# A change to a kernel

A Trainium2 kernel in raw Bass. Each change is traced through the code before it is run; then its result is given, and at the end why.

## The inputs

From the reference program:

~~~python
kernel_name = 'mk_perceiver_d4_seqx_r4_c803b6'
~~~

The reference program's inputs, by name, type and shape:

~~~text
x: float32 [2, 256, 256]
ctx_1024: float32 [2, 4096, 256]
L0_xattn_Wk: float32 [256, 256]
L0_xattn_Wv: float32 [256, 256]
L0_xattn_bv: float32 [256]
L0_xattn_Wq: float32 [256, 256]
L0_xattn_bq: float32 [256]
L0_xattn_Wo: float32 [256, 256]
L0_xattn_bo: float32 [256]
L0_attn_Wq: float32 [256, 256]
L0_attn_bq: float32 [256]
L0_attn_Wk: float32 [256, 256]
L0_attn_bk: float32 [256]
L0_attn_Wv: float32 [256, 256]
L0_attn_bv: float32 [256]
L0_attn_dist_emb: float32 [1023, 16]
L0_ffn_w_router: float32 [256, 8]
L0_ffn_w_up: float32 [7, 256, 1024]
L0_ffn_w_gate: float32 [7, 256, 1024]
L0_ffn_w_down: float32 [7, 1024, 256]
L0_ffn_ws_up: float32 [256, 1024]
L0_ffn_ws_gate: float32 [256, 1024]
L0_ffn_ws_down: float32 [1024, 256]
L1_xattn_ln_m_g: float32 [256]
L1_xattn_ln_m_b: float32 [256]
L1_xattn_ln_l_g: float32 [256]
L1_xattn_ln_l_b: float32 [256]
L1_xattn_Wq: float32 [256, 1024]
L1_xattn_Wkv: float32 [256, 2048]
L1_xattn_Wout: float32 [1024, 256]
L1_attn_Wq: float32 [256, 256]
L1_attn_Wk: float32 [256, 256]
L1_attn_Wv: float32 [256, 256]
L1_attn_Wo: float32 [256, 256]
L1_attn_Wbet: float32 [256, 16]
L1_attn_Wf: float32 [256, 16]
L1_attn_norm_w: float32 [256]
L1_ffn_Wg: float32 [256, 8]
L1_ffn_bg: float32 [8]
L1_ffn_W1: float32 [8, 256, 1024]
L1_ffn_b1: float32 [8, 1024]
L1_ffn_W2: float32 [8, 1024, 256]
L1_ffn_b2: float32 [8, 256]
L2_xattn_Wq: float32 [256, 256]
L2_xattn_bq: float32 [256]
L2_xattn_Wk: float32 [256, 256]
L2_xattn_bk: float32 [256]
L2_xattn_Wv: float32 [256, 256]
L2_xattn_bv: float32 [256]
L2_xattn_Wo: float32 [256, 256]
L2_xattn_bo: float32 [256]
L2_attn_ln1_g: float32 [256]
L2_attn_ln1_b: float32 [256]
L2_attn_Wqkv: float32 [256, 768]
L2_attn_bqkv: float32 [768]
L2_attn_Wo: float32 [256, 256]
L2_attn_bo: float32 [256]
L2_attn_ln2_g: float32 [256]
L2_attn_ln2_b: float32 [256]
L2_attn_W1: float32 [256, 1024]
L2_attn_b1: float32 [1024]
L2_attn_W2: float32 [1024, 256]
L2_attn_b2: float32 [256]
L2_ffn_expert_embeddings: float32 [8, 256]
L2_ffn_first_linear: float32 [8, 512, 256]
L2_ffn_second_linear: float32 [8, 256, 512]
L3_xattn_Wq: float32 [256, 256]
L3_xattn_bq: float32 [256]
L3_xattn_Wk: float32 [256, 256]
L3_xattn_bk: float32 [256]
L3_xattn_Wv: float32 [256, 256]
L3_xattn_bv: float32 [256]
L3_xattn_Wo: float32 [256, 256]
L3_xattn_bo: float32 [256]
L3_attn_W_in: float32 [1024, 256]
L3_attn_conv_w: float32 [512, 4]
L3_attn_conv_b: float32 [512]
L3_attn_W_x: float32 [96, 512]
L3_attn_W_dt: float32 [512, 64]
L3_attn_b_dt: float32 [512]
L3_attn_A_log: float32 [512, 16]
L3_attn_D_param: float32 [512]
L3_attn_W_out: float32 [256, 512]
L3_ffn_gate_w: float32 [16, 256]
L3_ffn_ws_in: float32 [256, 256]
L3_ffn_vs_in: float32 [256, 256]
L3_ffn_ws_out: float32 [256, 256]
L3_ffn_e_win: float32 [16, 256, 128]
L3_ffn_e_vin: float32 [16, 256, 128]
L3_ffn_e_wout: float32 [16, 128, 256]
~~~

## The kernel

This version passes the check below. Parts that the changes do not touch are left out, as marked.

~~~python
import itertools
from contextlib import ExitStack, contextmanager
import numpy as np
import concourse.bass as bass
from concourse import mybir
ALU = mybir.AluOpType
ACT = mybir.ActivationFunctionType
F32 = mybir.dt.float32
BF16 = mybir.dt.bfloat16
U32 = mybir.dt.uint32
AX = mybir.AxisListType.X
P = 128
B = 2
S = 256
# ... lines 15 to 20 left out
NH = 16
@contextmanager
def stage(nc, *names, also=()):
# ... lines 24 to 35 left out
class Tensors:
# ... lines 37 to 43 left out
        return self.held.enter_context(self.nc.sbuf_tensor(name, shape, dt))
    def sem(self, name):
# ... lines 46 to 52 stand in the diff
        mv = t.sb(name + "_mv", [P, TT, 2])
# ... lines 54 to 59 stand in the diff
            gb = t.sb(name + "_gb", [P, 2, KC])
            @block.sync
            def _(sp):
                sp.dma_start(gb[:, 0, :], gain).then_inc(load, 16)
                sp.dma_start(gb[:, 1, :], shift).then_inc(load, 16)
                if fetch is not None:
                    fetch(sp)
        elif fetch is not None:
            @block.sync
            def _(sp):
                fetch(sp)
        @block.vector
        def _(dve):
            for i in range(TT):
                nc.vector.bn_stats(stats[:, i, :], src[:, i, :]).then_inc(stats_done, 1)
# ... lines 75 to 78 left out
            nc.vector.tensor_scalar(std[:, :], mv[:, :, 1], eps, None, ALU.add).then_inc(var_done, 1)
# ... lines 80 to 82 left out
            for i in range(TT):
                nc.vector.tensor_scalar(dst[:, i, :], src[:, i, :], mv[:, i, 0:1], rstd[:, i:i + 1],
# ... lines 85 to 96 stand in the diff
            nc.scalar.activation(std[:, :], std[:, :], ACT.Sqrt).then_inc(std_done, 1)
            if gain is not None:
                act.wait_ge(load, 32)
            if dstT is not None:
                for half in range(2):
                    act.wait_ge(turned, HT * (half + 1))
                    for c in range(KC):
                        o, i = dstT[:, c, half * HT * P:(half + 1) * HT * P], flip[:, half, c, 0:HT * P]
                        if gain is not None:
# ... lines 106 to 108 left out
def projection_ahead(t, name, d, w, chunks=KC, bias=None):
# ... lines 110 to 112 left out
    def issue(sp):
# ... lines 114 to 116 left out
    held.issue = issue
    return held
def transpose_tokens(nc, k, src, dst, name, chunks=KC):
# ... lines 120 to 122 left out
        def _(pe):
            turn_chunks(nc, k, pe, src, flip, chunks, turned, copied)
        @block.scalar
        def _(act):
            copy_chunks(nc, act, flip, dst, chunks, turned, copied)
# ... lines 128 to 136 left out
def copy_chunks(nc, act, flip, dst, chunks, turned, copied):
    for c in range(chunks):
        act.wait_ge(turned, c + 1)
        nc.scalar.copy(dst[:, c, :], flip[:, c % 2, :]).then_inc(copied, 1)
def project_tokens(nc, k, src, w, name, chunks=KC, bias=None, held=None):
# ... lines 142 to 151 left out
            def _(sp):
                sp.dma_start(wt[:, :, :], w).then_inc(load, 16)
                if bias is not None:
                    sp.dma_start(br[:, :], bias).then_inc(load, 16)
# ... lines 156 to 170 left out
        def _(act):
            copy_chunks(nc, act, flip, srcT, chunks, turned, copied)
        @block.vector
        def _(dve):
            if bias is not None:
                dve.wait_ge(here, loads)
                nc.vector.tensor_tensor(k.X[:, :, :], k.X[:, :, :], br[:, :].unsqueeze(1).broadcast_to([P, TT, D]), ALU.add).then_inc(summed, 1)
                dve.wait_ge(summed, 1)
            for i in range(TT):
                dve.wait_ge(mm, i + 1)
                nc.vector.tensor_tensor(k.X[:, i, :], out[:, i, 0:D], k.X[:, i, :], ALU.add)
# ... lines 182 to 189 left out
            def _(sp):
                sp.dma_start(wt[:, :, :], w).then_inc(load, 16)
                if bias is not None:
                    sp.dma_start(br[:, :], bias).then_inc(load, 16)
        @block.tensor
        def _(pe):
            pe.wait_ge(here, loads)
            for i in range(TT):
                for c in range(chunks):
                    m = nc.tensor.matmul(out[:, i, 0:D], srcT[:, c, i * P:(i + 1) * P], wt[:, c, :],
                                         start=(c == 0), stop=(c == chunks - 1))
                m.then_inc(mm, 1)
# ... lines 202 to 212 left out
def context_attention_one_head(nc, k, d):
# ... lines 214 to 220 left out
    with Tensors(nc) as t:
# ... lines 222 to 235 left out
        with Tensors(nc) as u:
# ... lines 237 to 240 left out
            wo = u.sb("l0_wo", [P, KC, D])
# ... lines 242 to 245 left out
            def fetch(sp):
# ... lines 247 to 264 left out
                def _(sp):
                    fetch_more(sp)
# ... lines 267 to 285 left out
                def _(pool):
                    nc.gpsimd.memset(V1[:, :, D:D + 1], 1.0)
                    for j in range(1, NB, 2):
                        pool.wait_ge(loads[j // (NB // 4)], 16)
                        nc.gpsimd.tensor_copy(cTb[:, :, j * 512:(j + 1) * 512], cT[:, 0, :, j * 512:(j + 1) * 512])
# ... lines 291 to 357 left out
            def _(pool):
                pool.wait_ge(peaks, NP)
                for j in range(NB):
                    pool.wait_ge(loads[j // (NB // 4)], 32)
                    nc.gpsimd.tensor_copy(cTb[:, :, j * 512:(j + 1) * 512], cT[:, 1, :, j * 512:(j + 1) * 512]).then_inc(casts, 1)
# ... lines 363 to 522 left out
            def _(act):
                for c in range(KC):
                    act.wait_ge(turned, c + 1)
                    nc.scalar.copy(OT[:, c, :], flip[:, c, :]).then_inc(copied, 1)
            @block.vector
            def _(dve):
                nc.vector.tensor_tensor(k.X[:, :, :], k.X[:, :, :], bvo[:, :].unsqueeze(1).broadcast_to([P, TT, D]), ALU.add).then_inc(summed, 1)
                dve.wait_ge(summed, 1)
                for i in range(TT):
                    dve.wait_ge(mm, i + 1)
                    nc.vector.tensor_tensor(k.X[:, i, :], out[:, i, 0:D], k.X[:, i, :], ALU.add)
def linear_T(nc, k, srcT, dstT, w, name, bias=None, out_chunks=KC, in_chunks=KC):
# ... lines 535 to 537 left out
        ps = t.ps(name + "_ps", [P, 2, T])
        loads = 16 + 16 * (bias is not None)
        @block.sync
        def _(sp):
            sp.dma_start(wt[:, :, :], w).then_inc(load, 16)
            if bias is not None:
                sp.dma_start(bt[:, :], bias).then_inc(load, 16)
        @block.tensor
        def _(pe):
            pe.wait_ge(load, loads)
            for m in range(out_chunks):
                if m >= 2:
                    pe.wait_ge(ev, m - 1)
                for c in range(in_chunks):
                    i = nc.tensor.matmul(ps[:, m % 2, :], wt[:, c, m * P:(m + 1) * P], srcT[:, c, :],
                                         start=(c == 0), stop=(c == in_chunks - 1))
                i.then_inc(mm, 1)
        @block.scalar
        def _(act):
            act.wait_ge(load, loads)
            for m in range(out_chunks):
                act.wait_ge(mm, m + 1)
                if bias is not None:
                    nc.scalar.activation(dstT[:, m, :], ps[:, m % 2, :], ACT.Identity, bias=bt[:, m:m + 1]).then_inc(ev, 1)
                else:
                    nc.scalar.copy(dstT[:, m, :], ps[:, m % 2, :]).then_inc(ev, 1)
# ... lines 564 to 601 left out
    N = len(mine)
    TILES = KC * N
    def with_values(q):
        return sum(b for b, _, _ in mine[:q])
# ... lines 606 to 642 left out
        def products(pe, weights=()):
# ... lines 644 to 706 left out
def narrow_attention(nc, k, d, pre, KPd, Vd, OT):
# ... lines 708 to 723 left out
    with Tensors(nc) as u, stage(nc, *[pre + "_" + n for n in names]) as (block, *sems):
# ... lines 725 to 747 left out
        pss = u.ps(pre + "_pss", [P, 4, 512])
        psm = u.ps(pre + "_psm", [P, 3, 512])
        pso = u.ps(pre + "_pso", [P, 512])
# ... lines 751 to 814 left out
        def _(pool):
            nc.gpsimd.memset(vst[:, :, :, :, hd:VW], 1.0).then_inc(ones_in, 1)
            pool.wait_ge(ones_in, 1)
            nc.gpsimd.memset(KS[ONE:ONE + 1, 0, :, :], 1.0).then_inc(ones_rows, 1)
            pool.wait_ge(ones_rows, 1)
            nc.gpsimd.memset(KS[ONE:ONE + 1, 1, :, :], 1.0).then_inc(ones_rows, 1)
        @block.tensor
        def _(pe):
# ... lines 823 to 843 left out
            def picked(i):
# ... lines 845 to 849 left out
                nc.tensor.matmul(pss[:, 2 + i % 2, :], pick[:, 2 * (y % 2) + h, :], qp[:, 0, y // 2, :], start=True, stop=True).then_inc(sel_mm, 1)
# ... lines 851 to 861 left out
            def denominators(n):
# ... lines 863 to 865 left out
                nc.tensor.matmul(psm[:, x % 3, 0:S], sel[:, :], OT[:, y, b * S:(b + 1) * S], start=True, stop=True).then_inc(turn, 1)
# ... lines 867 to 891 left out
            def first_values(n, h):
# ... lines 893 to 898 left out
                for c in range(KC):
                    kt = 2 * r + h
                    i = nc.tensor.matmul(pss[:, 2 + n % 2, h * D:(h + 1) * D], cT[:, j % CRING, c, kt * P:(kt + 1) * P], wv[:, c, :],
# ... lines 902 to 907 stand in the diff
                    i = nc.tensor.matmul(pss[:, m, :], w[:, c, m * P:(m + 1) * P], k.NT[:, c, :], start=(c == 0), stop=(c == KC - 1),
                                         skip_group_check=True)
                i.then_inc(q_mm, 1)
            for part in range(2):
                for m in range(KC):
                    pe.wait_ge(q_act, KC * part + m + 1)
                    nc.tensor.matmul(pss[:, m, :], k.less[:, :], qp[:, part, m, :], start=False, stop=True,
                                     skip_group_check=True).then_inc((part1, part2)[part], 1)
# ... lines 916 to 949 left out
                        average(n - 1, STEPS - 1)
# ... lines 951 to 956 stand in the diff
            for part in range(3):
                for m in range(KC):
                    act.wait_ge((q_mm, part1, part2)[part], m + 1)
                    nc.scalar.activation(qp[:, part, m, :], pss[:, m, :], ACT.Identity, bias=bias[:, m:m + 1]).then_inc(q_act, 1)
            for i in range(2, 2 * NU):
                act.wait_ge(sel_mm, i + 1)
                nc.scalar.copy(QM[:, i // 2, i % 2, :], pss[:, 2 + i % 2, :]).then_inc(masked_more, 1)
            act.wait_ge(ones_in, 1)
            for n in range(NV):
# ... lines 966 to 969 left out
                nc.scalar.copy(vst[:, j % SRING, 2 * r:2 * r + 2, :, 0:hd],
                               pss[:, 2 + n % 2, :].rearrange("p (t h e) -> p t h e", t=2, h=NH)).then_inc(v_ev, 1)
            for a in range(UNITS * STEPS):
# ... lines 973 to 975 left out
                nc.scalar.activation(pr[:, a % RING, :, :].rearrange("p h q -> p (h q)"),
                                     pss[:, 2 * (a % 2):2 * (a % 2) + 2, :].rearrange("p x q -> p (x q)"), ACT.Exp, scale=SCALE).then_inc(exps, 1)
        @block.vector
        def _(dve):
# ... lines 980 to 989 left out
            def read_peaks(n, first, last):
                for i in range(first, last):
                    j, qt, h = peak_of(i)
                    x = written()
                    nc.vector.reduce_max(pk[:, n % 2, h * QT + qt, j:j + 1], psm[:, x % 3, :], AX).then_inc(turn_read, 1)
# ... lines 995 to 997 left out
            def take_rows(n):
                b, h0 = n // NU, n % NU * UH
                for e in range(2):
# ... lines 1001 to 1003 left out
                    nc.vector.tensor_copy(QS[ONE:ONE + 1, h0 + 2 * e:h0 + 2 * e + 2, b * S:(b + 1) * S],
                                          psm[ONE:ONE + 1, x % 3, :].rearrange("p (h q) -> p h q", h=2)).then_inc(turn_read, 1)
            def copy_out(n):
                b, y = divmod(n, NU)
                dve.wait_ge(averaged, STEPS * (n + 1))
                nc.vector.tensor_copy(OT[:, y, b * S:(b + 1) * S], pso[:, 0:S]).then_inc(o_copied, 1)
# ... lines 1010 to 1038 left out
def cross16(nc, k, d, pre):
    KPd, Vd = k.keys[pre], k.values[pre]
    with Tensors(nc) as t:
        wo = projection_ahead(t, pre + "p", d, pre + "_wo4", chunks=KC * 2, bias=pre + "_bo")
# ... lines 1043 to 1065 left out
def latent_attention(nc, k, d, pre, OT):
# ... lines 1067 to 1079 left out
    with Tensors(nc) as t:
# ... lines 1081 to 1088 left out
            def _(pool):
                nc.gpsimd.memset(mrow[:, :, :, :], 0.0)
        with nc.Fori(0, B) as b:
            with Tensors(nc) as u, stage(nc, *[pre + "_" + n for n in names]) as (block, *sems):
# ... lines 1093 to 1104 left out
                pss = u.ps(pre + "_pss", [P, 4, 512])
                psm = u.ps(pre + "_psm", [P, 2, 512])
                pso = u.ps(pre + "_pso", [P, 512])
                pst = u.ps(pre + "_pst", [P, 512])
# ... lines 1109 to 1154 left out
                def _(pe):
# ... lines 1156 to 1259 left out
                    def denominators(g, n):
# ... lines 1261 to 1266 left out
                        for e in range(2):
                            for h in range(2):
# ... lines 1269 to 1274 stand in the diff
                            if g == 0 or n >= 2:
                                tile(g, n)
# ... lines 1277 to 1296 left out
                            tile(g + 1, 1)
# ... lines 1298 to 1303 stand in the diff
                        act.wait_ge(tile_mm, TILES * g + n + 1)
                        if n < NK:
                            m, j = divmod(n, NB)
                            o, w_ = NQ[j]
                            i = nc.scalar.copy(K[:, m, o:o + w_], pss[:, n % 2, 0:w_])
                        else:
                            r = n - NK
                            i = nc.scalar.copy(V[:, 2 * r:2 * r + 2, :, :].rearrange("p t h e -> p (t h e)"), pss[:, n % 2, :])
                        i.then_inc(tile_ev, 1)
                    for g in range(GROUPS):
                        for n in range(TILES):
                            evict(g, n)
                        for a in range(ALL):
# ... lines 1317 to 1323 left out
                            nc.scalar.activation(pr[:, A % RING, :, :, :].rearrange("p h e q -> p (h e q)"),
                                                 pss[:, x:x + 2, :].rearrange("p h n -> p (h n)"), ACT.Exp, scale=SCALE).then_inc(exps, 1)
                @block.vector
                def _(dve):
# ... lines 1328 to 1332 left out
                    def take_queries(g):
                        dve.wait_ge(q_mm, g + 1)
                        for m in range(KC):
                            nc.vector.tensor_copy(Q[:, g % 2, m, :], psm[:, 0, m * S:(m + 1) * S]).then_inc(q_ev, 1)
                            nc.vector.tensor_copy(Qb[:, g % 2, m, :], psm[:, 0, m * S:(m + 1) * S]).then_inc(q_ev, 1)
# ... lines 1338 to 1348 left out
                    def take_rows(g, m):
                        dve.wait_ge(rows, KC * g + m + 1)
                        for h in range(2):
                            row = slice(64 * h, 64 * h + 1)
                            nc.vector.tensor_copy(mrow[row, m, :, :], pst[row, 0:S].unsqueeze(1).broadcast_to([1, 2, S])).then_inc(row_in, 1)
# ... lines 1354 to 1386 left out
                        normalize(g, 1)
# ... lines 1388 to 1394 stand in the diff
        project_residual(nc, k, OT, None, "L1p", chunks=NH * HD64 // P, held=wo)
# ... lines 1396 to 1403 left out
def experts(nc, k, pieces, name, n_experts, chunks, body, kind, weights, b1=None):
    gated = kind == "swiglu"
    NIN = 2 if gated else 1
# ... lines 1407 to 1409 left out
    NR = 2
    with nc.Fori(0, n_experts // body) as it, Tensors(nc) as t:
        with stage(nc, *[name + f"_load{i}" for i in range(PIECES)], name + "_w", name + "_in", name + "_act", name + "_hid",
# ... lines 1413 to 1420 left out
            pin = t.ps(name + "_pin", [P, NR, NIN, T])
# ... lines 1422 to 1431 left out
            def _(sp):
                if b1 is not None:
                    sp.dma_start(bt[:, :], b1[it]).then_inc(w_here, 16)
                for p in range(PIECES):
                    sp.dma_start(wt[:, p, :], pieces[it * PIECES + p]).then_inc(loads[p], 16)
            @block.gpsimd
            def _(pool):
# ... lines 1439 to 1444 stand in the diff
                            pe.wait_ge(loads[s // 2], 16)
                        if s >= NR:
                            pe.wait_ge(hid_done, s - NR + 1)
                        for part in range(NIN):
                            for c in range(KC):
                                m = nc.tensor.matmul(pin[:, s % NR, part, :], w_in(s, part, c), k.NT[:, c, :],
# ... lines 1451 to 1463 left out
            def _(act):
                if b1 is not None:
                    act.wait_ge(w_here, 17)
                for s in range(STEPS):
                    act.wait_ge(in_done, s + 1)
                    if gated:
                        if s >= 2:
                            act.wait_ge(hid_done, s - 1)
                        nc.scalar.activation(g_act[:, s % 2, :], pin[:, s % NR, 1, :], ACT.Silu).then_inc(act_done, 1)
                    else:
# ... lines 1474 to 1481 left out
                        else:
                            nc.scalar.activation(hT[:, s % 3, :], pin[:, s % NR, 0, :], ACT.Relu).then_inc(hid_done, 1)
            @block.vector
            def _(dve):
# ... lines 1486 to 1492 left out
                for s in range(STEPS):
                    if gated:
# ... lines 1495 to 1497 left out
                        nc.vector.tensor_tensor(hT[:, s % 3, :], pin[:, s % NR, 0, :], g_act[:, s % 2, :], ALU.mult).then_inc(hid_done, 1)
# ... lines 1499 to 1506 left out
def route(nc, k, d, name, E, kind, W, capacity=0, pos=None, loaded=None, held=None):
    K2 = kind in ("capacity_slots", "capacity_tokens")
    with Tensors(nc) as t, stage(nc, name + "_load", name + "_mm", name + "_chain", name + "_act", name + "_shifted", name + "_choices", also=() if held is None else (held.here,)) as (
# ... lines 1510 to 1519 left out
        kp = t.sb(name + "_kp", [P, TT, 2, E])
# ... lines 1521 to 1526 stand in the diff
        def _(pe):
            pe.wait_ge(here, LOADS)
            for i in range(TT):
# ... lines 1530 to 1535 stand in the diff
                    slots = oh[:, j, 0:2, :] if kind == "capacity_slots" else oh[:, j, 2:3, :]
                    return slots.rearrange("p a e -> p (a e)")
                for i in range(TT):
                    terms = [(pc[:, i, 0:CW], loaded.tri, chosen(i))] + [(pc[:, i, 0:CW], k.ones, chosen(j)) for j in range(i)]
                    if kind == "capacity_slots":
                        terms += [(pc[:, i, E:2 * E], k.ones, oh[:, j, 0, :]) for j in range(TT)]
# ... lines 1542 to 1547 stand in the diff
                act.wait_ge(mm, 1)
                nc.scalar.activation(lg[:, :, :], ps[:, :, :], ACT.Sigmoid).then_inc(act_done, 1)
            else:
                act.wait_ge(shifted, 1)
                nc.scalar.activation(ex[:, :, :], ex[:, :, :], ACT.Exp).then_inc(act_done, 1)
# ... lines 1553 to 1631 left out
def layer0_ff(nc, k, d):
# ... lines 1633 to 1637 left out
    xs = nc.dram_tensor("f0_slots", (SLOTS + T, D), F32, kind="Internal").ap()
    ys = nc.dram_tensor("f0_outputs", (SLOTS, D), F32, kind="Internal").ap()
    with Tensors(nc) as t:
        wr = t.sb(name + "_wr", [P, KC, E])
        tri = t.sb(name + "_tri", [P, P])
        dump = t.sb(name + "_dump", [P, TT])
        zeros = t.sb(name + "_zeros", [P, MT * D])
# ... lines 1645 to 1651 stand in the diff
            @block.sync
            def _(sp):
                sp.dma_start(wr[:, :, :], d["f0r_wr"]).then_inc(small, 16)
                sp.dma_start(tri[:, :], d["tri_below"]).then_inc(small, 16)
                sp.dma_start(dump[:, :], d["f0_dump"]).then_inc(small, 16)
                for p in range(PER):
                    sp.dma_start(ws[:, p, :], d["f0_pieces"][(E - 1) * PER + p]).then_inc(s_here[p], 16)
                sp.wait_ge(zeroed, 1)
                sp.dma_start(xs[0:SLOTS].rearrange("(p j) f -> p (j f)", j=MT), zeros[:, :]).then_inc(cleared, 16)
# ... lines 1661 to 1663 left out
        with stage(nc, *[name + "_" + n for n in names], also=(small, cleared, k.moved, k.back, *s_here)) as (block, *sems):
# ... lines 1665 to 1695 left out
            pin = t.ps(name + "_pin", [P, 2, 2, 512])
            py = t.ps(name + "_py", [P, 2, 512])
# ... lines 1698 to 1706 left out
            def _(sp):
                def weights(j):
# ... lines 1709 to 1726 left out
            def _(pool):
                pool.wait_ge(cleared, 16)
                pool.wait_ge(slots, 1)
                for i in range(TT):
                    pool.indirect_dma_start(xs, bass.IndirectOffsetOnAxis(to_slot[:, i:i + 1], 0), k.N[:, i, :], None).then_inc(moved, 16)
                pool.wait_ge(y_out, 16 * MT)
                for i in range(TT):
                    pool.indirect_dma_start(Z[:, i, :], None, ys, bass.IndirectOffsetOnAxis(of_slot[:, i:i + 1], 0)).then_inc(back, 16)
            @block.tensor
            def _(pe):
# ... lines 1737 to 1789 left out
                    for n, (left, j) in enumerate([(tri, i)] + [(k.ones, j) for j in range(i)]):
                        m = nc.tensor.matmul(pr[:, (TT + i) * E:(TT + i + 1) * E], left[:, :], oh[:, j, :], start=(n == 0), stop=(n == i))
# ... lines 1792 to 1797 stand in the diff
                    shared_down(i)
                turn(0)
# ... lines 1800 to 1809 left out
            def _(act):
                def shared(s):
# ... lines 1812 to 1814 left out
                    nc.scalar.activation(g_act[:, s % 2, :], pin[:, s % 2, 1, :], ACT.Silu).then_inc(s_act, 1)
# ... lines 1816 to 1825 left out
                for q in range(2 * MT):
# ... lines 1827 to 1829 left out
                    nc.scalar.activation(g_act[:, q % 2, :], pin[:, q % 2, 1, :], ACT.Silu).then_inc(t_act, 1)
# ... lines 1831 to 1833 left out
            def _(dve):
# ... lines 1835 to 1839 left out
                def shared(s):
                    dve.wait_ge(s_act, s + 1)
                    nc.vector.tensor_tensor(hS[:, s, :], pin[:, s % 2, 0, :], g_act[:, s % 2, :], ALU.mult).then_inc(s_hid, 1)
# ... lines 1843 to 1901 left out
def slot_loads(nc, t, d, name, E, kind):
# ... lines 1903 to 1908 left out
    def issue(sp):
# ... lines 1910 to 1913 left out
    loaded.issue = issue
    return loaded
def layer1_ff(nc, k, d):
# ... lines 1917 to 1923 left out
    with Tensors(nc) as t:
# ... lines 1925 to 1938 left out
            def _(sp):
                loaded.issue(sp)
                sp.dma_start(bt[:, :], d["f1_b1"]).then_inc(small, 16)
                sp.dma_start(iota[:, :], d["slot_iota"]).then_inc(small, 16)
                load_expert(sp, 0)
# ... lines 1944 to 1946 left out
        with stage(nc, *[name + "_" + n for n in names], also=(loaded.here, *pieces, small, biased)) as (block, *sems):
            (marked, weighted, gath, gath_act, gath_dve, up_mm, gelu, down_mm, tail_mm, y_ev, turned, turn_ev, out_mm) = sems
            G = t.sb(name + "_G", [P, TT, E, CW])
            GL = t.sb(name + "_GL", [P, TT, E, TAIL])
# ... lines 1951 to 1953 left out
            pin = t.ps(name + "_pin", [P, 2, 512])
# ... lines 1955 to 1963 left out
            def _(sp):
                for e in range(1, RING):
                    load_expert(sp, e)
                sp.dma_start(Y[:, E:KT, :], d["f1_b2"]).then_inc(biased, 16)
                for e in range(RING, E):
                    sp.wait_ge(tail_mm, 1)
                    load_expert(sp, e)
            @block.gpsimd
            def _(pool):
                for n, (e0, e1) in enumerate(GROUPS):
                    pool.wait_ge(gath, KC * (n + 1))
                    nc.gpsimd.tensor_tensor(GL[:, :, e0:e1, :], G[:, :, e0:e1, P:CW],
                                            W[:, :, e0:e1].unsqueeze(3).broadcast_to([P, TT, e1 - e0, TAIL]), ALU.mult).then_inc(weighted, 1)
                    nc.gpsimd.tensor_tensor(G[:, :, e0:e1, 0:P], G[:, :, e0:e1, 0:P],
                                            W[:, :, e0:e1].unsqueeze(3).broadcast_to([P, TT, e1 - e0, P]), ALU.mult).then_inc(weighted, 1)
                pool.wait_ge(weighted, 2 * len(GROUPS))
                nc.gpsimd.tensor_copy(GL[:, :, :, CAP - P], W[:, :, :]).then_inc(weighted, 1)
# ... lines 1981 to 2124 left out
def layer2_ff(nc, k, d):
# ... lines 2126 to 2128 left out
    with Tensors(nc) as t:
# ... lines 2130 to 2141 left out
            def _(sp):
                loaded.issue(sp)
                sp.dma_start(iota[:, :], d["slot_iota"][:, 0:CAP]).then_inc(small, 16)
                load_expert(sp, 0)
# ... lines 2146 to 2148 left out
        with stage(nc, *[name + "_" + n for n in names], also=(loaded.here, *pieces, small)) as (block, *sems):
            (marked, weighted, gath, gath_act, gath_dve, up_mm, hid, down_mm, y_ev, turned, turn_ev, out_mm) = sems
            G = t.sb(name + "_G", [P, TT, E, CAP])
# ... lines 2152 to 2160 left out
            def _(sp):
                for e in range(1, E):
                    load_expert(sp, e)
            @block.gpsimd
            def _(pool):
                pool.wait_ge(marked, 1)
                nc.gpsimd.tensor_tensor(GW[:, :, :, :], G[:, :, :, :], W[:, :, :].unsqueeze(3).broadcast_to([P, TT, E, CAP]),
                                        ALU.mult).then_inc(weighted, 1)
# ... lines 2169 to 2262 left out
        e, _, h = ins[0].shape
# ... lines 2264 to 2298 left out
    held.loads = q_load, k_load, v_load = [t.sem(pre + "_" + n + "_load") for n in "qkv"]
# ... lines 2300 to 2306 left out
    held.issue = issue
    return held
def latent_projections(nc, k, d, pre, held, qT, kT, V, fetch=None):
# ... lines 2310 to 2317 left out
            def _(sp):
                fetch(sp)
# ... lines 2320 to 2334 left out
        def _(act):
            for n, dst in enumerate((qT, kT)):
                act.wait_ge(loads[n], 32)
                for m in range(KC):
                    act.wait_ge(qk_mm, n * KC + m + 1)
                    nc.scalar.activation(dst[:, m, :], psT[:, n * KC + m, :], ACT.Identity, bias=bqk[:, n, m:m + 1])
        @block.vector
        def _(dve):
            nc.vector.memset(V[:, :, D:D + HD16], 0.0)
            dve.wait_ge(v_load, 32)
            for i in range(TT):
                dve.wait_ge(v_mm, i + 1)
                nc.vector.tensor_tensor(V[:, i, 0:D], psv[:, i, 0:D], bv[:, :], ALU.add)
def attention_tables(t, d, pre, relative):
# ... lines 2349 to 2351 left out
    def issue(sp):
        sp.dma_start(held.mask[:, :], d["mask16"]).then_inc(held.here, 16)
        sp.dma_start(held.table[:, :, :], d["rel_emb" if relative else "causal"]).then_inc(held.here, 16)
    held.issue = issue
    return held
def self_attention(nc, k, d, pre, held, qT, kT, V, O, relative):
    hd, HPC, RW = HD16, P // HD16, 3 * P
    N = B * NH
    PAIRS = N // 2
    MR = 12 if relative else N
    LAG = 4 if relative else 0
# ... lines 2363 to 2368 left out
    with Tensors(nc) as u:
        names = "masked scaled_keys rel_dve rel_act rel out0 out1 out2 out3 add0 add1 add2 add3 add4 add5 add6 add7 scored summed peak expd turned pT_done av evicted flipped chain scaled added".split()
        with stage(nc, *[pre + "_" + n for n in names], also=(held.here,)) as (block, *sems):
# ... lines 2372 to 2394 left out
            pss = u.ps(pre + "_pss", [P, 2, QT, S])
            pst = u.ps(pre + "_pst", [P, 2, QT, QT, P])
            pso = u.ps(pre + "_pso", [P, 2, 512])
            psr = u.ps(pre + "_psr", [P, 2, 512])
# ... lines 2399 to 2438 left out
            def _(pe):
# ... lines 2440 to 2460 left out
                def flip(f):
# ... lines 2462 to 2464 left out
                    for qt in range(QT):
                        m = nc.tensor.transpose(pso[:, 1, qt * P:(qt + 1) * P], avs[:, qt * P:(qt + 1) * P], k.ident[:, :])
                    m.then_inc(flipped, 1)
                def products(p, x):
# ... lines 2469 to 2474 stand in the diff
                    for r in range(2):
                        part = slice(64 * r, 64 * r + 64)
                        nc.tensor.matmul(psr[:, r, 0:RW], (qz, kz)[side][part, (2 * p + r) % MR, i * P:(i + 1) * P],
                                         emb[part, side, P * (1 - i):P * (1 - i) + RW], start=True, stop=True).then_inc(rel, 1)
                def scores(p):
                    b, _, c, _ = where(2 * p)
                    if relative:
# ... lines 2482 to 2489 left out
                    for qt in range(QT):
                        for r in range(2):
                            part = slice(64 * r, 64 * r + 64)
                            m = nc.tensor.matmul(pss[:, r, qt, :], qz[part, (2 * p + r) % MR, qt * P:(qt + 1) * P], keys[part, c, b * S:(b + 1) * S],
                                                 start=(qt == 0), stop=not relative, skip_group_check=True)
                    if relative:
                        for r in range(2):
                            for qt in range(QT):
                                for kt in range(QT):
# ... lines 2499 to 2510 stand in the diff
                        products(p, 1)
                    if 0 <= a < PAIRS:
# ... lines 2513 to 2515 left out
                    if relative and p < PAIRS:
                        products(p, 2)
                    if 0 <= t < PAIRS:
                        turn(2 * t)
                    if relative and p < PAIRS:
# ... lines 2521 to 2526 stand in the diff
                def link(i):
# ... lines 2528 to 2530 left out
                def copy_row(p, x):
# ... lines 2532 to 2535 left out
                    nc.vector.tensor_copy(rows[:, n % 4, x, :], psr[:, 1, 0:RW]).then_inc(rel_dve, 1)
                def total(n):
# ... lines 2538 to 2542 left out
                    nc.vector.tensor_tensor(sc[:, n % 4, :, :], pss[:, n % 2, :, :], add[:, n % AR, 0:QT, :] if relative else held.table[:, :, :], ALU.add).then_inc(summed, 1)
# ... lines 2544 to 2577 left out
            def _(act):
# ... lines 2579 to 2591 left out
                def copy_turned(n):
# ... lines 2593 to 2595 left out
                    nc.scalar.copy(pT[:, n % 2, :, :, :], pst[:, n % 2, :, :, :]).then_inc(pT_done, 1)
                for p in range(PAIRS + LAG + 3):
# ... lines 2598 to 2614 left out
                    if 0 <= a < PAIRS and a % 2:
# ... lines 2616 to 2618 left out
                        nc.scalar.copy(avs[:, :], pso[:, 0, 0:S]).then_inc(evicted, 1)
def layer0_self(nc, k, d):
    k.rel_scratch = nc.dram_tensor("offset_rows", (NH, 4, P, 3 * P), F32, kind="Internal").ap()
    with Tensors(nc) as t:
        weights = latent_weights(t, d, "s0")
# ... lines 2624 to 2633 left out
        def _(dve):
            nc.vector.tensor_tensor(dst[:, :, :], dst[:, :, :], src[:, :, :], ALU.add)
def rotation_ahead(t, d, name):
# ... lines 2637 to 2639 left out
    def issue(sp):
        sp.dma_start(held.rot[:, :], d["rope_swap"]).then_inc(held.here, 16)
        sp.dma_start(held.tab[:, :, :], d["rope_tables"]).then_inc(held.here, 16)
    held.issue = issue
    return held
def rotate(nc, k, held, both, name):
    with Tensors(nc) as t, stage(nc, name + "_mm", name + "_a", name + "_b", also=(held.here,)) as (block, mm, ca, cb):
# ... lines 2647 to 2658 stand in the diff
            for n, xT in enumerate(both):
                for c in range(KC):
# ... lines 2661 to 2667 left out
def layer2_self(nc, k, d):
    with Tensors(nc) as t:
        X0 = t.sb("s2_X0", [P, TT, D])
        with stage(nc, "s2_keep", "s2_keep1") as (block, _u, _v):
            @block.vector
            def _(dve):
                nc.vector.tensor_copy(X0[:, :, :], k.X[:, :, :])
# ... lines 2675 to 2677 left out
        with Tensors(nc) as u:
            weights = latent_weights(u, d, "s2")
            tables = attention_tables(u, d, "s2", False)
            turns = rotation_ahead(u, d, "s2r")
            wo = projection_ahead(u, "s2p", d, "s2_wo", bias="s2_bo")
            def fetch(sp):
                turns.issue(sp)
                tables.issue(sp)
# ... lines 2686 to 2692 stand in the diff
            V = u.sb("s2_V", [P, TT, D + HD16])
            O = u.sb("s2_O", [P, TT, D])
            latent_projections(nc, k, d, "s2", weights, qT, kT, V, fetch=fetch_more)
            rotate(nc, k, turns, (qT, kT), "s2r")
            self_attention(nc, k, d, "s2", tables, qT, kT, V, O, False)
            project_tokens(nc, k, O, None, "s2p", bias=True, held=wo)
        layer_norm(nc, k, k.X, k.N, "s2m", k.NT, gain=d["s2_g2"], shift=d["s2_h2"])
        with stage(nc, "s2_b2_unused", "s2_b2_unused1", also=(b2_load,)) as (block, _u, _v):
            @block.vector
            def _(dve):
                nc.vector.memset(W[:, :, :], 1.0)
                dve.wait_ge(b2_load, 16)
                nc.vector.tensor_tensor(X0[:, :, :], X0[:, :, :], b2[:, :].unsqueeze(1).broadcast_to([P, TT, D]), ALU.add)
# ... lines 2706 to 2749 left out
def delta_blocks(nc, k, d, heads, gates, packed, own, cx, last):
    NB = GROUP // C8
    NG = S // GROUP
    with Tensors(nc) as t, stage(nc, "b_load", "b_zero", "b_chain", "b_prod", "b_used", "b_done", "b_out", *["bn_" + n for n in cx.SEMS], also=cx.w_here) as (
# ... lines 2754 to 2759 left out
        G = t.sb("b_G", [P, NB, C8, C8])
        H = t.sb("b_H", [P, NB, C8, C8])
        X = t.sb("b_X", [P, NB, C8, 2 * HD16])
# ... lines 2763 to 2791 left out
        def _(pe):
            share.products(pe, cx.w_here)
        @block.gpsimd
        def _(pool):
            nc.gpsimd.memset(H[:, :, :, :], 0.0).then_inc(zeroed, 1)
            pool.wait_ge(load, 64)
            for s in range(C8):
                nc.gpsimd.tensor_tensor(qp[:, s, :, s:C8, :], Q[:, :, s:C8, :],
                                        K[:, :, s, :].unsqueeze(2).broadcast_to([P, NB, C8 - s, HD16]), ALU.mult).then_inc(prod, 1)
        @block.scalar
        def _(act):
            for n in range(share.turns):
                if n == share.turns // 2:
                    act.wait_ge(zeroed, 3)
                    nc.scalar.copy(pk[:, :, C8, 0:HD16], E[:, :, C8 - 1, 0].unsqueeze(2).broadcast_to([P, NB, HD16])).then_inc(done, 1)
                share.reads(act, n)
# ... lines 2808 to 2900 left out
        def _(pe):
            share.products(pe)
# ... lines 2903 to 2956 left out
def layer1_self(nc, k, d):
    heads = nc.dram_tensor("delta_heads", (3, B, NH, S, HD16), F32, kind="Internal").ap()
    gates = nc.dram_tensor("delta_gates", (2, B, NH, S), F32, kind="Internal").ap()
    with Tensors(nc) as t:
# ... lines 2961 to 2966 left out
        wo = projection_ahead(t, "dp", d, "d_wo")
        def fetch(sp):
# ... lines 2969 to 3018 left out
            def _(act):
                act.wait_ge(gmm, 1)
                nc.scalar.activation(g[:, :], pg[:, :], ACT.Sigmoid).then_inc(gate, 1)
                for i in range(TT):
                    act.wait_ge(mm, i + 1)
                    nc.scalar.activation(q[:, i, :], ps[:, 0, i % 2, 0:D], ACT.Silu).then_inc(silu, 1)
                    nc.scalar.activation(kk[:, i, :], ps[:, 1, i % 2, 0:D], ACT.Silu).then_inc(silu, 1)
                act.wait_ge(sq, 3)
                nc.scalar.activation(nrm[:, :, :], nrm[:, :, :], ACT.Sqrt).then_inc(root, 1)
# ... lines 3028 to 3047 left out
        packed = nc.dram_tensor("delta_packed", (B, NH, S // C8 * (C8 + 1), ROW), F32, kind="Internal").ap()
        own = nc.dram_tensor("delta_own", (B, NH, VH, S, VL), F32, kind="Internal").ap()
        with Tensors(nc) as u:
            cx.room(u)
# ... lines 3052 to 3055 left out
        with Tensors(nc) as u, stage(nc, "g_turned", "g_copied", "g_chain", "g_root", also=(nw_load,)) as (block, turned, copied, chain, root):
# ... lines 3057 to 3068 stand in the diff
                def link(i):
# ... lines 3070 to 3090 left out
            def _(act):
                act.wait_ge(root, 1)
                nc.scalar.activation(ms[:, :, :], ms[:, :, :], ACT.Sqrt).then_inc(root, 1)
        project_tokens(nc, k, O, None, "dp", held=wo)
def layer3_self(nc, k, d):
    DI, NS, R, KW = 512, 16, 64, 4
    DC = DI // P
    XD = R + 2 * NS
    SEG = B * DC
    with Tensors(nc) as t:
# ... lines 3101 to 3109 left out
        wo = projection_ahead(t, "mp", d, "m_wout", chunks=DC)
        in_load, dt_load = t.sem("m_in_load"), t.sem("m_dt_load")
        def fetch(sp):
# ... lines 3113 to 3115 left out
        layer_norm(nc, k, k.X, k.N, "mn", k.NT, fetch=fetch)
        with Tensors(nc) as u, stage(nc, "m_mm", "m_ev", "m_zero", "m_conv", "m_xc_done", also=(in_load,)) as (block, mm, ev, zero, conv, xc_done):
# ... lines 3118 to 3123 stand in the diff
                sp.dma_start(wdt[:, :], d["m_wdt"]).then_inc(dt_load, 16)
                wo.issue(sp)
            @block.tensor
            def _(pe):
                pe.wait_ge(in_load, 48)
                for m in range(2 * DC):
                    if m >= 2:
                        pe.wait_ge(ev, m - 1)
# ... lines 3132 to 3137 stand in the diff
                    act.wait_ge(mm, m + 1)
                    if m < DC:
# ... lines 3140 to 3172 left out
            def _(pe):
                pe.wait_ge(dt_load, 32)
                for c in range(DC):
                    m = nc.tensor.matmul(px[:, :], wx[:, c, :], xc[:, c, :], start=(c == 0), stop=(c == DC - 1))
                m.then_inc(mm, 1)
                pe.wait_ge(ev, 1)
                for c in range(DC):
                    nc.tensor.matmul(pd[:, c, :], wdt[:, c * P:(c + 1) * P], dbl[0:R, :], start=True, stop=True).then_inc(dmm, 1)
# ... lines 3181 to 3215 left out
        with Tensors(nc) as u, stage(nc, "o_dx", "o_rows", "o_crow", "o_abar", "o_seg", "o_bu", "o_scan", "o_prod", "o_sum", "o_chain") as (
# ... lines 3217 to 3223 left out
            pb = u.ps("o_pb", [P, 2, 2, T])
            py = u.ps("o_py", [P, DC, T])
            @block.tensor
            def _(pe):
                for n in range(NS + 2):
                    if n < NS:
# ... lines 3230 to 3232 left out
                        for x in range(2):
                            r = R + NS * x + n
                            m = nc.tensor.matmul(pb[:, n % 2, x, :], k.ident[0:XD, r:r + 1].broadcast_to([XD, P]), dbl[:, :], start=True, stop=True)
                        m.then_inc(rows_done, 1)
                    if n >= 2:
                        pe.wait_ge(prod, n - 1)
# ... lines 3239 to 3244 stand in the diff
                    if n >= 2:
                        act.wait_ge(scan, n - 1)
# ... lines 3247 to 3252 left out
                    nc.scalar.copy(cr[:, n % 2, :], pb[:, n % 2, 1, :]).then_inc(crow, 1)
# ... lines 3254 to 3268 left out
            def _(dve):
# ... lines 3270 to 3288 left out
                nc.vector.tensor_tensor(y[:, :, :], py[:, :, :], y[:, :, :], ALU.add).then_inc(chain, 1)
# ... lines 3290 to 3314 left out
        k.X = t.sb("X", [P, TT, D])
        k.N = t.sb("N", [P, TT, D])
        k.NT = t.sb("NT", [P, KC, T])
        k.ident = t.sb("ident", [P, P])
# ... lines 3319 to 3325 left out
            def _(sp):
                sp.dma_start(k.X[:, :, :], d["x"]).then_inc(load, 16)
                sp.dma_start(k.ident[:, :], d["ident"]).then_inc(load, 16)
                sp.dma_start(k.iota[:, :], d["iota16"]).then_inc(load, 16)
                sp.dma_start(k.twos[:, :], d["twos"]).then_inc(load, 16)
                sp.wait_ge(load, 64)
            @block.gpsimd
            def _(pool):
                nc.gpsimd.memset(k.onesb[:, :], 1.0)
                nc.gpsimd.memset(k.ones[:, :], 1.0)
            @block.vector
            def _(dve):
                dve.wait_ge(load, 64)
                nc.vector.tensor_scalar(k.less[:, :], k.ident[:, :], -1.0, None, ALU.mult)
# ... lines 3340 to 3344 left out
            def _(sp):
                sp.dma_start(out.rearrange("b (i p) f -> p (b i) f", p=P), k.X[:, :, :]).then_inc(stored, 16)
                sp.wait_ge(stored, 16)
# ... lines 3348 to 3379 left out
~~~

## The check

Each version is built for the chip and then run in the instruction-level simulator with its race detector on. The run must end, and the outputs must be finite and agree with the reference within bounds. A version can fail by a data race, a semaphore race, a deadlock, NaN or inf, wrong values, a read of memory that it has not written, or a refusal by the build. The simulator fills memory that was never written with NaN and refuses most reads of bytes that still belong to an earlier tile.

## Change 1, to the kernel above

~~~diff
--- before.py
+++ after.py
@@ -46,7 +46,10 @@
         return self.held.enter_context(self.nc.semaphore(name))
     def ps(self, name, shape, dt=F32):
         return self.held.enter_context(self.nc.psum_tensor(name, shape, dt))
-def layer_norm(nc, k, src, dst, name, dstT=None, gain=None, shift=None, eps=1e-5, fetch=None):
+def keep_busy(nc, k, room, n):
+    for _ in range(n):
+        nc.tensor.matmul(room, k.ident[:, :], k.ident[:, :], start=True, stop=True, skip_group_check=True)
+def layer_norm(nc, k, src, dst, name, dstT=None, gain=None, shift=None, eps=1e-5, fetch=None, idle=11):
     with Tensors(nc) as t, stage(nc, name + "_load", name + "_stats", name + "_var", name + "_std", name + "_rstd", name + "_normed",
                                  name + "_turned") as (block, load, stats_done, var_done, std_done, rstd_done, normed, turned):
         stats = t.sb(name + "_bn", [P, TT, 6])
@@ -54,6 +57,7 @@
         std = t.sb(name + "_sd", [P, TT])
         rstd = t.sb(name + "_rs", [P, TT])
         HT = TT // 2
+        spare = t.ps(name + "_spare", [P, P])
         if dstT is not None:
             flip = t.ps(name + "_flip", [P, 2, KC, 512])
         if gain is not None:
@@ -85,12 +89,14 @@
                                         ALU.subtract, ALU.mult).then_inc(normed, 1)
         @block.tensor
         def _(pe):
+            keep_busy(nc, k, spare[:, :], idle)
             if dstT is not None:
                 for i in range(TT):
                     pe.wait_ge(normed, i + 1)
                     for c in range(KC):
                         m = nc.tensor.transpose(flip[:, i // HT, c, i % HT * P:(i % HT + 1) * P], dst[:, i, c * P:(c + 1) * P], k.ident[:, :])
                     m.then_inc(turned, 1)
+                keep_busy(nc, k, spare[:, :], 2)
         @block.scalar
         def _(act):
             act.wait_ge(var_done, TT + 1)
@@ -902,6 +908,7 @@
                                          start=(c == 0), stop=(c == KC - 1))
                 if h == 1:
                     i.then_inc(v_mm, 1)
+            keep_busy(nc, k, psm[:, 2, 0:P], 14)
             pe.wait_ge(w_here, 48)
             for m in range(KC):
                 for c in range(KC):
@@ -951,6 +958,7 @@
             average(UNITS - 1, STEPS - 2)
             average(UNITS - 1, STEPS - 1)
             denominators(UNITS - 1)
+            keep_busy(nc, k, pss[:, 0, 0:P], 10)
         @block.scalar
         def _(act):
             act.wait_ge(w_here, 48)
@@ -1269,6 +1277,7 @@
                                 i = nc.tensor.matmul(pst[64 * h:64 * h + 64, 0:S], k.ones[:, 0:64], acc[:, n, e, h, :],
                                                      start=(e == 0), stop=(e == 1), skip_group_check=True)
                         i.then_inc(den, 1)
+                    keep_busy(nc, k, pss[:, 3, 0:P], 20)
                     queries(0)
                     for g in range(GROUPS):
                         for n in range(TILES):
@@ -1298,6 +1307,7 @@
                     average(GROUPS - 1, ALL - 2)
                     average(GROUPS - 1, ALL - 1)
                     denominators(GROUPS - 1, 1)
+                    keep_busy(nc, k, pss[:, 0, 0:P], 9)
                 @block.scalar
                 def _(act):
                     def evict(g, n):
@@ -1388,7 +1398,7 @@
 def layer1_cross(nc, k, d):
     with Tensors(nc) as t:
         wo = projection_ahead(t, "L1p", d, "L1x_wo", chunks=NH * HD64 // P)
-        layer_norm(nc, k, k.X, k.N, "L1na", fetch=wo.issue)
+        layer_norm(nc, k, k.X, k.N, "L1na", fetch=wo.issue, idle=14)
         layer_norm(nc, k, k.N, k.N, "L1nb", k.NT, gain=d["L1x_lg"], shift=d["L1x_lb"])
         OT = t.sb("L1x_OT", [P, NH * HD64 // P, T])
         latent_attention(nc, k, d, "L1x", OT)
@@ -1439,6 +1449,7 @@
                 nc.gpsimd.tensor_copy(wi[:, :, :], weights[:, :, bass.ds(it * body, body)]).then_inc(w_here, 1)
             @block.tensor
             def _(pe):
+                keep_busy(nc, k, pin[:, NR - 1, NIN - 1, 0:P], 10)
                 for s in range(STEPS + 1):
                     if s < STEPS:
                         if s % 2 == 0:
@@ -1521,6 +1532,7 @@
         at = t.sb(name + "_at", [P, TT, 2, E])
         ps = t.ps(name + "_ps", [P, TT, E])
         pc = t.ps(name + "_pc", [P, TT, 512])
+        spare = t.ps(name + "_spare", [P, P])
         CW = 2 * E if kind == "capacity_slots" else E
         here, LOADS = (loaded.here, loaded.loads) if K2 else (held.here, held.need)
         @block.tensor
@@ -1530,6 +1542,7 @@
                 for c in range(KC):
                     m = nc.tensor.matmul(ps[:, i, :], k.NT[:, c, i * P:(i + 1) * P], wr[:, c, :], start=(c == 0), stop=(c == KC - 1))
             m.then_inc(mm, 1)
+            keep_busy(nc, k, spare[:, :], 13 if kind == "capacity_slots" else 18)
             if K2:
                 pe.wait_ge(choices, 1)
                 def chosen(j):
@@ -1542,6 +1555,7 @@
                     for n, (o, left, right) in enumerate(terms):
                         m = nc.tensor.matmul(o, left[:, :], right, start=(n == 0), stop=(n == len(terms) - 1), skip_group_check=True)
                 m.then_inc(mm, 1)
+            keep_busy(nc, k, spare[:, :], 7)
         @block.scalar
         def _(act):
             if kind == "sigmoid_top4":
@@ -1645,7 +1659,11 @@
         ws = t.sb(name + "_ws", [P, PER, PW])
         small, cleared = t.sem(name + "_small"), t.sem(name + "_cleared")
         s_here = [t.sem(name + f"_s_here{p}") for p in range(PER)]
-        with stage(nc, name + "_zero", name + "_pre1") as (block, zeroed, _v):
+        with Tensors(nc) as u, stage(nc, name + "_zero", name + "_pre1") as (block, zeroed, _v):
+            spare = u.ps(name + "_spare", [P, P])
+            @block.tensor
+            def _(pe):
+                keep_busy(nc, k, spare[:, :], 8)
             @block.vector
             def _(dve):
                 nc.vector.memset(zeros[:, :], 0.0).then_inc(zeroed, 1)
@@ -1792,6 +1810,7 @@
                 for i in range(TT):
                     m = nc.tensor.matmul(pr[:, 2 * TT * E:(2 * TT + 1) * E], k.ones[:, :], oh[:, i, :], start=(i == 0), stop=(i == TT - 1))
                 m.then_inc(ranked, 1)
+                keep_busy(nc, k, py[:, 0, 0:P], 15)
                 for s in range(2, CH):
                     shared_up(s)
                 for i in range(TT):
@@ -2469,6 +2488,8 @@
                     side, i = divmod(x, 2)
                     if x == 0:
                         pe.wait_ge(masked, 4 * (p + 1))
+                    if 0 < p < LAG or p == 0 and x:
+                        keep_busy(nc, k, pst[:, 0, 0, 0, :], 2)
                     if 4 * p + x >= 1:
                         pe.wait_ge(rel_act, 4 * p + x)
                         pe.wait_ge(rel_dve, 4 * p + x)
@@ -2499,12 +2520,17 @@
                                     m = nc.tensor.matmul(pss[:, r, qt, kt * P:(kt + 1) * P], add[:, (2 * p + r) % AR, 2 + kt, qt * P:(qt + 1) * P],
                                                          k.ident[:, :], start=False, stop=(kt == QT - 1), skip_group_check=True)
                     m.then_inc(scored, 1)
+                keep_busy(nc, k, pst[:, 0, 0, 0, :], 14 if relative else 6)
                 if relative:
                     pe.wait_ge(load, 32)
                 for p in range(PAIRS + LAG + 3):
                     s, t, a = p - LAG, p - LAG - 1, p - LAG - 2
                     if relative and p < PAIRS:
                         products(p, 0)
+                    if relative and s == PAIRS - LAG:
+                        pe.wait_ge(rel_act, 4 * PAIRS)
+                        pe.wait_ge(rel_dve, 4 * PAIRS)
+                        keep_busy(nc, k, psr[:, 0, 0:P], 10)
                     if 0 <= s < PAIRS:
                         scores(s)
                     if relative and p < PAIRS:
@@ -2521,6 +2547,7 @@
                         products(p, 3)
                     if 0 <= t < PAIRS:
                         turn(2 * t + 1)
+                keep_busy(nc, k, psr[:, 0, 0:P], 8)
             @block.vector
             def _(dve):
                 links = [0]
@@ -2647,12 +2674,14 @@
         load, rot, tab = held.here, held.rot, held.tab
         tmp = t.sb(name + "_tmp", [P, 2, KC, T])
         ps = t.ps(name + "_ps", [P, 2, KC, T])
+        spare = t.ps(name + "_spare", [P, P])
         @block.tensor
         def _(pe):
             pe.wait_ge(load, 32)
             for n, xT in enumerate(both):
                 for c in range(KC):
                     nc.tensor.matmul(ps[:, n, c, :], rot[:, :], xT[:, c, :], start=True, stop=True).then_inc(mm, 1)
+            keep_busy(nc, k, spare[:, :], 16)
         @block.vector
         def _(dve):
             dve.wait_ge(load, 32)
@@ -2686,7 +2715,7 @@
             def fetch_more(sp):
                 wo.issue(sp)
                 sp.dma_start(b2[:, :], d["s2_b2"]).then_inc(b2_load, 16)
-            layer_norm(nc, k, X0, k.X, "s2i", fetch=weights.issue)
+            layer_norm(nc, k, X0, k.X, "s2i", fetch=weights.issue, idle=22)
             layer_norm(nc, k, k.X, k.N, "s2n", k.NT, gain=d["s2_g1"], shift=d["s2_h1"], fetch=fetch)
             qT = u.sb("s2_qT", [P, KC, T])
             kT = u.sb("s2_kT", [P, KC, T])
@@ -3057,12 +3086,14 @@
             sqr = u.sb("g_sq", [P, TT, D])
             ms = u.sb("g_ms", [P, TT, NH])
             ps = u.ps("g_ps", [P, QT, VL, P])
+            spare = u.ps("g_spare", [P, P])
             @block.tensor
             def _(pe):
                 for i in range(QT):
                     for x in range(VL):
                         m = nc.tensor.transpose(ps[:, i, x, :], oA[:, i * P:(i + 1) * P, x], k.ident[:, :])
                     m.then_inc(turned, 1)
+                keep_busy(nc, k, spare[:, :], 20)
             @block.vector
             def _(dve):
                 links = [0]
@@ -3118,6 +3149,7 @@
             xp = u.sb("m_xp", [P, DC, B, KW - 1 + S])
             cv = u.sb("m_cv", [P, 2, T])
             ps = u.ps("m_ps", [P, 2, T])
+            spare = u.ps("m_spare", [P, P])
             @block.sync
             def _(sp):
                 sp.dma_start(wx[:, :, :], d["m_wx"]).then_inc(dt_load, 16)
@@ -3132,6 +3164,7 @@
                     for c in range(KC):
                         i = nc.tensor.matmul(ps[:, m % 2, :], w[:, c, m * P:(m + 1) * P], k.NT[:, c, :], start=(c == 0), stop=(c == KC - 1))
                     i.then_inc(mm, 1)
+                keep_busy(nc, k, spare[:, :], 18)
             @block.scalar
             def _(act):
                 for m in range(2 * DC):
@@ -3239,6 +3272,7 @@
                         for c in range(DC):
                             m = nc.tensor.matmul(py[:, c, :], k.ident[:, :], pr[:, n % 2, c, :], start=(n == 2), stop=(n == NS + 1))
                         m.then_inc(summed, 1)
+                keep_busy(nc, k, pb[:, 0, 0, 0:P], 16)
             @block.scalar
             def _(act):
                 for n in range(NS):
~~~

### Trace

1. Hunks in order.
- `keep_busy` is new: n matmuls of `k.ident` by `k.ident` into a given [P,128] fp32 room, start=True, no wait and no increment.
- `layer_norm` gains PSUM `spare`, allocated before `flip`, with `idle` matmuls first and 2 last.
- `narrow_attention` writes `psm[:,2,0:P]` 14 times, then `pss[:,0,0:P]` 10 times.
- `latent_attention` writes `pss[:,3,0:P]` 20 times, then `pss[:,0,0:P]` 9 times.
- `layer1_cross` and `layer2_self` change only an `idle` count.
- `experts` writes `pin[:,NR-1,NIN-1,0:P]` 10 times.
- `route` gains `spare`, written 13 or 18 times and then 7.
- `layer0_ff` gains a scoped `spare` (8 matmuls) and writes `py[:,0,0:P]` 15 times.
- `self_attention` writes `pst[:,0,0,0,:]` and `psr[:,0,0:P]`, and adds waits for `rel_act` and `rel_dve` at 4*PAIRS.
- `rotate`, the `g_` stage and the `m_` stage gain `spare`; the `o_` stage writes `pb[:,0,0,0:P]`.

2. Is the new operation legal, and are its inputs written? Both operands are the fp32 SBUF tensor `k.ident` [128,128]. The output is 128 fp32 columns, 512 bytes, inside one bank in every room named. `k.ident` is filled by `sp.dma_start(k.ident[:, :], d["ident"]).then_inc(load, 16)`, and SP waits `load` 64 before its part of that first stage ends. No printed line writes `k.ident` again. The operand holds.

3. PSUM space, 8 banks per partition. The shapes give D=256, KC=2, T=512, TT=4, QT=2. In `layer_norm`, `flip` is 2*2*2048 = 8192 bytes, 4 banks, and `spare` makes 5. In `route`, `ps` takes 1, `pc` 4 and `spare` 1, so 6. In `rotate`, `ps` is 4 banks and `spare` makes 5. The `m_` stage has 2+1. The `g_` stage holds `ps` of 2*VL*512 bytes plus one bank; with the 128 partitions of `oA` split over B*NH=32 and VH, VL would be 4, giving 2+1. Four of the full stages (narrow 4+3+1, latent 4+2+1+1, self 2+2+2+2, scan 4+4) receive no new tensor. Whether a caller holds PSUM around `layer_norm` is not printed; the callers shown hold SBUF tensors.

4. `layer_norm`: can the last two matmuls touch a bank that ScalarE is reading? ACT reads `flip[:, half, c, 0:HT*P]` after `turned` reaches 2 or 4, and PE issues the trailing pair just after the last transpose increments `turned` to 4, so the two overlap. If `spare` fills its own bank, nothing meets. If the allocator packed 512 bytes without padding, `flip` would begin in the same bank, and the Trainium skill's "PSUM — Partial Sum Buffer" page says PE writing against ACT reading in one bank and quadrant is a collision. The allocator is not printed. The printed lines settle no overlap, so this stays a residual risk. At the head, `spare` is written before anything uses `flip`.

5. `narrow_attention` head. The call sits at body level after the nested helper `first_values`. `psm` slot 2 is first produced for a reader by the third use of `x % 3`, on PE after these matmuls. PE matmuls complete in program order, by the skill's "TensorE: Matmul & The Clock Gate" page, so that use's `turn` increment follows them. The real write has start=True. No group is open in the bank.

6. `narrow_attention` tail, room `pss[:,0]`. Readers are the three q passes, `QM` and `vst` copies from slots 2 and 3, and the exps on slots 2*(a%2) and the next. The last trip with a%2=0 is a=UNITS*STEPS-2. `average(UNITS - 1, STEPS - 1)` and the one before it consume those probabilities, so they must follow the exps; their wait lines are left out. `denominators` then needs `OT` from `copy_out`, which waits `averaged`. The dataflow puts all exps ahead of the filler.

7. `latent_attention`. At the head of each loop trip `pss` bank 3 has no reader in this block; tile evictions read n%2, banks 0 and 1, and scores come later on PE itself. At the tail, both averages of the last group and `denominators(GROUPS - 1, 1)` precede the room in bank 0. Its readers, evictions and exps, feed those averages. DVE's last work is on the other printed rooms. The next trip reopens the stage.

8. `experts`. For gated, the room is `pin[:,1,1]`; otherwise it is `pin[:,1,0]`. Step s=0 writes slot 0, and s=1 writes slot 1 with `start=(c == 0)` assumed on the left-out half of the line. ACT reads slot 1 only after `in_done` 2, after the filler in PE order. A previous Fori trip's reader is behind the stage's end. Does the stage end wait for completion? The left-out body of `stage` would tell; `latent_projections` ends with ACT and DVE writes having no increment whose data the next stage uses, so the passing design depends on completion there.

9. `route` and `layer0_ff`. `spare` in `route` follows `ps` and `pc`. Even packed by bytes, with `ps` at TT*E*4 bytes, it would start past `pc`'s fourth 2 KiB row, and `pc[:,3,0:CW]` would lie nearly 2 KiB before it. In the pre-stage, `with Tensors(nc) as u, stage(...)` exits the stage before freeing `spare`. For `py[:,0]`, the filler follows `ranked` and precedes `shared_down(i)`, the first printed use of a down output. Lines 1737 to 1789 are left out, so an earlier use of `py` cannot be excluded.

10. `self_attention`, `pst` room. N=32, PAIRS=16. The first 14 (or 6) matmuls precede the loop. With relative, LAG=4: in `products`, p=0 with x=1..3 and p=1..3 write `pst`. The first `turn(0)` comes at t=p-5=0, so p=5. p=4 adds none. No ACT `copy_turned` has run by p=3. In the other case `products` is never called.

11. The new waits. `s == PAIRS - LAG` means s=12, p=16, the first trip without products. Can `rel_act` and `rel_dve` reach 64? Product number 4p+x waits for both to be at 4p+x: product 1 waits 1, product 30 waits 30, product 63 waits 63. Thus one increment each per product, 64 in all after the last copy. `copy_row` shows `rel_dve` rising by 1. Could copy 63 depend on `scores(12)`? Product 63 is issued at p=15, along with turn(21); its copies need only `rel` at 128 and rows slots. The vector and scalar copy loops are partly hidden, but those engines serve p<PAIRS work in the matching trip, and PE has issued everything of trip 15. No cycle appears. After the waits, `psr` bank 0's last reader is finished, so ten writes are safe. The final 8 on `psr[:,0]` also follow; without relative, nothing printed reads `psr`.

12. The scan stage. The last loop trip n=17 waits `prod` 16. `pb[:,0,0]` last carried n=14; its B row feeds bu, scan, prod of that step, all before prod 16. `py` occupies other banks, so DVE reading it after `summed` does not meet the filler. `rotate`, `g_` and `m_` fillers come after their 4-, 2- and 2-bank tensors, so their rooms begin on a fresh bank whether or not small tensors are padded. That sets aside bank sharing there.

13. Weighing. Filler values are never read, and no accumulation group is open in any room where the order is printed. The riskiest new access is the trailing pair in `layer_norm` beside ACT's reads of `flip`; it is kept apart by `spare = t.ps(name + "_spare", [P, P])` being a separate tensor, provided it gets its own bank. The added waits are met by 64 increments. The forecast is a pass, with a bank conflict as the main remaining way to fail.

Verdict before the run: it passes the check (chance of passing: 85 in 100).

### Result

The version passed the check. It also gave the right result on a Trainium2 chip.

## Why change 1 passed

A near version failed with a data race:

~~~text
PsumBankConflict: PSUM bank conflict (core 0): Activation READ(s0_psr) and the earlier PE WRITE(s0_psr) both use PSUM bank 6, partitions 0-31, and nothing orders them: the earlier instruction is PE instruction #1060 and engine Activation is only synchronized with PE instructions through #1047.
Prior Instruction I-2874 :  PE Matmult out=[dt.float32@s0_psr_set:[[1024, 128], [1, 128]]] in=[dt.float32@ident_set:[[128, 128], [1, 128]], dt.float32@ident_set:[[128, 128], [1, 128]]] start_tensor_calc=True stop_tensor_calc=True tile_size=(128, 128) tile_position=(0, 0) 
[cut]
~~~

From that version to this one:

~~~diff
--- before.py
+++ after.py
@@ -909,5 +909,5 @@
                 if h == 1:
                     i.then_inc(v_mm, 1)
-            keep_busy(nc, k, pso[:, 0:P], 14)
+            keep_busy(nc, k, psm[:, 2, 0:P], 14)
             pe.wait_ge(w_here, 48)
             for m in range(KC):
@@ -2529,4 +2529,6 @@
                         products(p, 0)
                     if relative and s == PAIRS - LAG:
+                        pe.wait_ge(rel_act, 4 * PAIRS)
+                        pe.wait_ge(rel_dve, 4 * PAIRS)
                         keep_busy(nc, k, psr[:, 0, 0:P], 10)
                     if 0 <= s < PAIRS:
~~~

The tightest place is the filler `keep_busy(nc, k, psr[:, 0, 0:P], 10)` at `s == PAIRS - LAG`, which is trip p=16. The last products, `products(15, 3)`, may still be being copied out of `psr` by ScalarE. The ScalarE copy loop is left out, but the filler increments nothing of its own, and the message shows ScalarE synchronized with PE only through #1047, before the filler.

`pe.wait_ge(rel_act, 4 * PAIRS)` closes it: 16 pairs times 4 products is 64, so PE holds the filler until ScalarE has counted its 64th copy. The matching `rel_dve` wait covers VectorE, whose printed copy reads `psr[:, 1, 0:RW]`, another bank.

The near version had the same filler without these two waits. Its other difference, `pso` in place of `psm` in `narrow_attention`, lies in another stage and does not touch `s0_psr`. Its message names a PE matmul of `ident` by `ident` into `s0_psr`, and an Activation read in bank 6 on partitions 0-31. Activation is synchronized with PE only through #1047, while the write is #1060. With `pss`, `pst` and `pso` at two banks each, bank 6 is `psr[:, 0]`. The write is one of these ten, not the final eight: it is only 13 PE instructions past #1047, while `scores(12)` to `scores(15)`, with 12 matmuls each, stand between the ten and the eight.

The rule is that PE and ScalarE may not touch one bank and quadrant unordered. The message and the skill's PSUM page both state it. The chip result was also right.

The trace in hindsight. Step 11 decided it: product 4p+x waits for 4p+x, giving 64 increments, so the new waits can be met and the last reader of `psr` bank 0 is done. Recounted, this holds. Step 13 ranked the `layer_norm` pair as riskiest, while the near run shows that the `psr` filler is where a conflict really appears; step 11 had closed it. Steps 3, 4 and 9 left open caller PSUM, allocator padding and early `py` use; steps 6, 8 and 11 leaned on left-out waits, the `stage` body and the hidden ScalarE copy loop. The pass settles these for the simulator, without showing which mechanism does it; the message confirms that ScalarE reads `psr`.

To carry over. When filler matmuls are put into a PSUM bank that another engine has drained before, check that PE is ordered after the last drain before the filler, by a wait on its increment or on work that follows it, or by the stage's end, and that the count of any wait added for this can be reached by work already issued.
